# A change to a kernel

A Trainium2 kernel in raw Bass. Each change is traced through the code before it is run; then its result is given, and at the end why.

## The inputs

From the reference program:

~~~python
kernel_name = 'mk_adaln_d2_jaxref_r8_f3b044'
~~~

The reference program's inputs, by name, type and shape:

~~~text
L0_attn_x: float32 [32, 256, 128]
L0_attn_W_qkv: float32 [384, 128]
L0_attn_b_qkv: float32 [384]
L0_attn_W_out: float32 [128, 128]
L0_attn_b_out: float32 [128]
L0_ffn_Wr: float32 [128, 8]
L0_ffn_W1: float32 [8, 128, 512]
L0_ffn_W2: float32 [8, 512, 128]
L0_c: float32 [32, 128]
L0_wmod: float32 [128, 768]
L1_attn_ln_scale: float32 [128]
L1_attn_ln_bias: float32 [128]
L1_attn_wq: float32 [128, 128]
L1_attn_wk: float32 [128, 128]
L1_attn_wv: float32 [128, 128]
L1_ffn_rms_w: float32 [128]
L1_ffn_gate_w: float32 [8, 128]
L1_ffn_W1: float32 [8, 128, 512]
L1_ffn_b1: float32 [8, 512]
L1_ffn_W2: float32 [8, 512, 128]
L1_ffn_b2: float32 [8, 128]
L1_c: float32 [32, 128]
L1_wmod: float32 [128, 768]
~~~

## The kernel

This version passes the check below. Parts that the changes do not touch are left out, as marked.

~~~python
from contextlib import ExitStack
import concourse.bass as bass
from concourse import mybir
F32 = mybir.dt.float32
BF16 = mybir.dt.bfloat16
I32 = mybir.dt.int32
ACT = mybir.ActivationFunctionType
ALU = mybir.AluOpType
AX = mybir.AxisListType
P = 128
B, S, D = 32, 256, 128
NT = S // P
H, HD = 16, 8
HH = H // 2
E, F = 8, 512
FC = F // P
VW = 32
TOK = 256
TAIL = E
PADS = E + TAIL
TOKEN, REV, W0, W1 = range(D, D + 4)
W = D + 4
REGION = B * S + TOK
# ... lines 24 to 40 left out
    def after(self, b, n=None):
        return 2 * self.per + b * self.per + (self.per if n is None else n)
class Transfers:
    def __init__(self, handles, dmas, begun=1):
        self.handles, self.step, self.begun = handles, 16 * dmas, begun
    def __getitem__(self, u):
        return self.handles[u]
    def start(self, eng):
        for h in self.handles:
            for x in h if isinstance(h, list) else [h]:
                eng.sem_inc(x, self.step * self.begun)
    def of(self, k):
        return self.step * (k + 1 + self.begun)
# ... lines 54 to 77 left out
def build(nc, a, out):
    with ExitStack() as ctx:
# ... lines 80 to 151 left out
        h2 = [sb(f"h2{u}", [P, NT, W]) for u in range(2)]
        h3 = [sb(f"h3{u}", [P, NT, W]) for u in range(2)]
# ... lines 154 to 200 left out
        with nc.Block() as block:
# ... lines 202 to 228 left out
            def _(dve):
# ... lines 230 to 238 left out
                for u in range(2):
                    ch.mark(dve.memset(h3[u][:, :, :], 0.0))
# ... lines 241 to 272 left out
        for layer in range(2):
            with nc.cleanup_on_exit():
                attention(nc, layer, locals())
            with nc.cleanup_on_exit():
                experts(nc, layer, locals())
# ... lines 278 to 280 left out
def run_ticks(eng, tick, ch=None, per=0):
    def peeled(i):
        return lambda off: (i + off, (i + off) // 2, (i + off) % 2) if 0 <= i + off < B else None
# ... lines 284 to 288 left out
    with eng.Fori(0, pairs) as k:
        if ch:
            ch.loop(k, 2 * per)
        for i in (DEPTH, DEPTH + 1):
            tick(lambda off: (k * 2 + (i + off), k + (i + off) // 2, (i + off) % 2))
# ... lines 294 to 299 left out
def attention(nc, l, g):
    (X, XR, X1, st, mv, rs, xn, hT, qk, rem, parts, stack, vals, mx, mneg, mrow, probs, heads, rsum, On, OnT, yT,
     st2, mv2, rs2, xn2, front_rows, back_rows, xh, qs_bias, h2, h3, h2T, newt, lg, rt, r1, sel, slot_in, token_ids, run) = (g[n] for n in (
        "X XR X1 st mv rs xn hT qk rem parts stack vals mx mneg mrow probs heads rsum On OnT yT "
        "st2 mv2 rs2 xn2 front_rows back_rows xh qs_bias h2 h3 h2T newt lg rt r1 sel slot_in token_ids run").split())
# ... lines 305 to 352 left out
    with nc.Block() as block:
        @block.sync
        def _(sp):
            def rows_of(view, b):
                return view[bass.ds(b, 1)].rearrange("o p t d -> (o p) t d")
            def mod_of(layer, b, first, n):
                return mod_rows[layer][bass.ds(b, 1), first * D:(first + n) * D]\
# ... lines 360 to 434 left out
        def _(pool):
# ... lines 436 to 454 left out
            def residual_base(b, k, u):
                def row(n, x):
                    return x[:, n:n + 1, :].broadcast_to([P, NT, D])
                pool.wait_ge(xn_ready.handle, xn_ready.after(b))
                pool.wait_ge(base_out[u], base_out.of(k - 1))
                h = xh[u][:, :, :]
                ch.link(pool.tensor_tensor(h, xn[u][:, :, :], row(0, lnrow), ALU.mult))
                ch.link(pool.tensor_tensor(h, h, row(1, lnrow), ALU.add))
                ch.link(pool.tensor_tensor(h, h, row(GA, front_rows[u]), ALU.mult))
                pool.tensor_tensor(h, h, X[u][:, :, :], ALU.add).then_inc(base_ready.handle, 1)
            def modulate(b, k, u):
                pool.wait_ge(xn2_ready.handle, xn2_ready.after(b))
                pool.wait_ge(back_in[u], back_in.of(k))
                pool.wait_ge(scattered.handle, scattered.after(b - 2))
                ch.link(pool.tensor_tensor(h2[u][:, :, 0:D], xn2[:, :, :],
                                           back_rows[u][:, CB - GA:CB - GA + 1, :].broadcast_to([P, NT, D]), ALU.mult))
                pool.tensor_tensor(h2[u][:, :, 0:D], h2[u][:, :, 0:D],
                                   back_rows[u][:, SB - GA:SB - GA + 1, :].broadcast_to([P, NT, D]), ALU.add)\
                    .then_inc(h2_ready.handle, 1)
            def scatter(b, k, u):
                pool.wait_ge(slots_ready.handle, slots_ready.after(b))
                ch.apart()
                for c in range(n_choice):
                    for t in range(NT):
                        pool.indirect_dma_start(gathered[l], bass.IndirectOffsetOnAxis(ap=slot_in[u][:, c, t:t + 1], axis=0),
                                                (h3 if l else h2)[u][:, t, :], None).then_inc(scat_out[u], 16)
            def scatter_done(b, k, u):
                pool.wait_ge(scat_out[u], scat_out.of(k))
                pool.sem_inc(scattered.handle, 1)
            def tick(at):
                if l and at(2):
# ... lines 486 to 495 stand in the diff
                    modulate(*at(-2))
                if at(-3):
                    scatter_done(*at(-3))
            run_ticks(pool, tick, ch, 10 if l else 5)
        @block.scalar
        def _(act):
            start(act, rsqrt, h_ready, v_ready, onT_read, y_read, rsqrt2, h2T_read, w_exp, mT_read, b_exp, o_read, qk_f32)
            if l == 1:
                start(act, h_rsqrt, rms_rsqrt)
            ch = Chain(act, act_order)
            act.preload_act_table_set("natural_log_exp_and_others")
            def rsqrt_of(b, var, dst, ready, sig):
                act.wait_ge(ready.handle, ready.after(b))
                ch.link(act.activation(dst, var, ACT.Ln))
                act.activation(dst, dst, ACT.Exp, scale=-0.5).then_inc(sig.handle, 1)
            def first_rsqrt(b, k, u):
                rsqrt_of(b, mv[u][:, :, 1], rs[u][:, :], stats, rsqrt)
            def inner_rsqrt(b, k, u):
                rsqrt_of(b, mv[u][:, :, 1], rs[u][:, :], h_stats, h_rsqrt)
            def second_rsqrt(b, k, u):
                rsqrt_of(b, mv2[:, :, 1], rs2[:, :], stats2, rsqrt2)
            def rms_rsqrt_of(b, k, u):
                rsqrt_of(b, mv2[:, :, 1], rs2[:, :], rms_stats, rms_rsqrt)
            def first_h(b, k, u):
                act.wait_ge(xn_T.handle, xn_T.after(b))
                act.wait_ge(v_proj.handle, v_proj.after(b - 2))
                act.activation(hT[u][:, :], M0[:, 0:S], ACT.Identity,
                               bias=ln_cols[:, 1:2] if l else mod[:, SA, bass.ds(b, 1)],
                               scale=ln_cols[:, 0:1] if l else mod[:, CA, bass.ds(b, 1)]).then_inc(h_ready.handle, 1)
            def read_qk(b, k, u):
                act.wait_ge(qk_proj.handle, qk_proj.after(b))
# ... lines 527 to 544 left out
                act.wait_ge(m_in[1 - u][half], m_in.of(k - 1 + u))
                act.activation(mrow[half][:, :], M0b[0:2 * HH, 2 * S:3 * S], ACT.Copy).then_inc(mT_read.handle, 1)
            def exps(b, k, u, c):
                act.wait_ge(b_scores.handle, b_scores.after(b, c + 1))
                g4 = c // 2
                act.wait_ge(pv.handle, pv.after(b, g4 - 1) if g4 >= 2 else pv.after(b - 1, g4 + 3))
                act.activation(probs[c % 4][:, :, :, :], Bp[c % 2][:, :, :, :], ACT.Exp,
                               scale=EXP_SCALE[l][c // 4]).then_inc(b_exp.handle, 1)
            def head_sums(b, k, u, g):
                act.wait_ge(pv.handle, pv.after(b, g + 1))
                act.wait_ge(o_T.handle, o_T.after(b, g - 1) if g >= 2 else o_T.after(b - 1, g + 3))
                act.activation(heads[g % 2][:, :], M1[:, 0:S], ACT.Copy).then_inc(o_read.handle, 1)
            def read_on(b, k, u):
                act.wait_ge(on_T.handle, on_T.after(b))
                act.activation(OnT[:, :], M0[:, 0:S], ACT.Copy).then_inc(onT_read.handle, 1)
            def read_y(b, k, u):
                act.wait_ge(y_proj.handle, y_proj.after(b))
                act.activation(yT[:, :], M0[:, S:2 * S], ACT.Identity, bias=gob[:, bass.ds(b, 1)],
                               scale=mod[:, GA, bass.ds(b, 1)]).then_inc(y_read.handle, 1)
            def second_h(b, k, u):
                act.wait_ge(h2_T.handle, h2_T.after(b))
                if l:
                    act.activation(h2T[:, :], M0[:, 0:S], ACT.Identity, scale=ln_cols[:, 2:3]).then_inc(h2T_read.handle, 1)
                else:
                    act.activation(h2T[:, :], M0[:, 0:S], ACT.Copy).then_inc(h2T_read.handle, 1)
            def weights(b, k, u):
                act.wait_ge(w_den.handle, w_den.after(b))
                if l:
                    act.activation(rt[:, 4, :, :], rt[:, 3, :, :], ACT.Exp).then_inc(w_exp.handle, 1)
                else:
                    act.activation(r1[:, 5, :], r1[:, 4, :], ACT.Exp).then_inc(w_exp.handle, 1)
            def tick(at):
# ... lines 577 to 610 stand in the diff
                if at(-1):
                    head_sums(*at(-1), 1)
# ... lines 613 to 628 stand in the diff
            start(dve, stats, xn_ready, x1_ready, stats2, xn2_ready, logits_read, slots_ready, pos_read,
                  sel_ready, w_den, a_max, o_norm, m_split)
            if l == 1:
                start(dve, h_rows, h_stats, rms_stats, h3_ready)
            ch = Chain(dve, dve_order)
            if l == 1:
                ch.link(dve.tensor_copy(run[:, :], region_row[:, :]))
            def aggregate(st, mv):
                ch.settle_apart()
                for t in range(NT):
                    ch.mark(dve.bn_aggr(mv[:, t, :], st[:, t, :]))
                ch.settle()
            def moments(x, st, mv, sig, eps=EPS[l]):
                for t in range(NT):
                    ch.mark(dve.bn_stats(st[:, t, :], x[:, t, :]))
                aggregate(st, mv)
                dve.tensor_scalar(mv[:, :, 1], mv[:, :, 1], eps, None, ALU.add).then_inc(sig.handle, 1)
            def newton(mv, rs):
                n = newt
                ch.link(dve.tensor_tensor(n[:, 0, :], mv[:, :, 1], rs[:, :], ALU.mult))
                ch.link(dve.scalar_tensor_tensor(out=n[:, 1, :], in0=n[:, 0, :], scalar=-0.5, in1=rs[:, :],
                                                 op0=ALU.mult, op1=ALU.mult))
                ch.link(dve.scalar_tensor_tensor(out=n[:, 2, :], in0=n[:, 1, :], scalar=1.5, in1=rs[:, :],
                                                 op0=ALU.add, op1=ALU.mult))
            def normed(x, mv, rs, dst, sig):
                newton(mv, rs)
                n = newt
                for t in range(NT):
                    ins = dve.tensor_scalar(dst[:, t, :], x[:, t, :], mv[:, t, 0:1], n[:, 2, t:t + 1],
                                            ALU.subtract, ALU.mult)
                    if t < NT - 1:
                        ch.mark(ins)
                ch.settle()
                ins.then_inc(sig.handle, 1)
            def first_stats(b, k, u):
                dve.wait_ge(x_in[u], x_in.of(k))
                moments(X[u], st, mv[u], stats)
            def first_norm(b, k, u):
                dve.wait_ge(rsqrt.handle, rsqrt.after(b))
                dve.wait_ge(xn_T.handle, xn_T.after(b - 2))
                normed(X[u], mv[u], rs[u], xn[u], xn_ready)
            def added_stats(b, k, u):
                dve.wait_ge(x2_ready.handle, x2_ready.after(b))
                moments(X[u], st, mv[u], stats)
            def outer_norm(b, k, u):
                dve.wait_ge(rsqrt.handle, rsqrt.after(b))
# ... lines 675 to 685 stand in the diff
                normed(xn[u], mv[u], rs[u], xn[u], xn_ready)
            def row_max(b, k, u, h):
                dve.wait_ge(a_scores.handle, a_scores.after(b, h + 1))
                if h == 0:
                    dve.wait_ge(m_split.handle, m_split.after(b - 2))
                dve.tensor_reduce(mx[u][:, h, :], A[h % 2][:, :, :], AX.X, ALU.max).then_inc(a_max.handle, 1)
            def split_max(b, k, u, half):
                dve.wait_ge(a_max.handle, a_max.after(b, HH * (half + 1)))
                dve.wait_ge(m_T.handle, m_T.after(b - 1, half + 1))
                v = mx[u][:, HH * half:HH * half + HH, :].rearrange("p h t -> p t h")
                ch.link(dve.tensor_scalar(mneg[:, half, :, 0, :], v, -1.0, None, ALU.mult))
                dve.scalar_tensor_tensor(out=mneg[:, half, :, 1, :], in0=v, scalar=-1.0, in1=mneg[:, half, :, 0, :],
                                         op0=ALU.mult, op1=ALU.subtract).then_inc(m_split.handle, 1)
            def normalise(b, k, u, g):
                dve.wait_ge(o_T.handle, o_T.after(b, g + 1))
                if g == 0:
                    if l:
                        dve.wait_ge(x1_ready.handle, x1_ready.after(b - 2))
                    else:
                        dve.wait_ge(on_T.handle, on_T.after(b - 2))
                dve.wait_ge(o_norm.handle, o_norm.after(b, g) if g else o_norm.after(b - 1))
                o = M1[:, S:2 * S].rearrange("p (t j w) -> p t j w", t=NT, j=4)
                ch.link(dve.reciprocal(rsum[:, :, :], o[:, :, :, HD]))
                dst = On[u][:, :, 4 * g:4 * g + 4, :] if l == 0 else \
                    On[u][:, :, :, :].rearrange("p t (h f) d -> p t f h d", f=2)[:, :, g // 2, 4 * (g % 2):4 * (g % 2) + 4, :]
                dve.tensor_tensor(dst, o[:, :, :, 0:HD],
                                  rsum[:, :, :].unsqueeze(3).broadcast_to([P, NT, 4, HD]), ALU.mult)\
                    .then_inc(o_norm.handle, 1)
            def residual(b, k, u):
                dve.wait_ge(back_in[u], back_in.of(k))
                dve.wait_ge(x1_out[u], x1_out.of(k - 1))
                if l:
                    dve.wait_ge(o_norm.handle, o_norm.after(b))
                    ch.link(dve.tensor_tensor(X1[u][:, :, :], On[u][:, :, :, :].rearrange("p t h d -> p t (h d)"),
                                              back_rows[u][:, 0:1, :].broadcast_to([P, NT, D]), ALU.mult))
                    dve.tensor_tensor(X1[u][:, :, :], X1[u][:, :, :], XR[u][:, :, :], ALU.add).then_inc(x1_ready.handle, 1)
                else:
                    dve.wait_ge(y_T.handle, y_T.after(b))
                    dve.tensor_tensor(X1[u][:, :, :], XR[u][:, :, :], M0[:, 0:S].rearrange("p (t d) -> p t d", t=NT),
                                      ALU.add).then_inc(x1_ready.handle, 1)
            def second_stats(b, k, u):
                dve.wait_ge(x1_ready.handle, x1_ready.after(b))
                moments(X1[u], st2, mv2, stats2)
            def second_norm(b, k, u):
                dve.wait_ge(rsqrt2.handle, rsqrt2.after(b))
                dve.wait_ge(h2_ready.handle, h2_ready.after(b - 1))
                normed(X1[u], mv2, rs2, xn2, xn2_ready)
            def rms_moments(b, k, u):
                dve.wait_ge(h2_ready.handle, h2_ready.after(b))
                for t in range(NT):
                    ch.mark(dve.bn_stats(st2[:, t, :], h2[u][:, t, 0:D]))
                aggregate(st2, mv2)
                ch.link(dve.tensor_tensor(mv2[:, :, 0], mv2[:, :, 0], mv2[:, :, 0], ALU.mult))
                dve.scalar_tensor_tensor(out=mv2[:, :, 1], in0=mv2[:, :, 1], scalar=EPS_IN, in1=mv2[:, :, 0],
                                         op0=ALU.add, op1=ALU.add).then_inc(rms_stats.handle, 1)
            def rms_norm(b, k, u):
                dve.wait_ge(rms_rsqrt.handle, rms_rsqrt.after(b))
                newton(mv2, rs2)
                dve.wait_ge(scattered.handle, scattered.after(b - 2))
                ch.mark(dve.tensor_scalar(h3[u][:, 0, 0:D], h2[u][:, 0, 0:D], newt[:, 2, 0:1], None, ALU.mult))
                ch.settle()
                dve.tensor_scalar(h3[u][:, 1, 0:D], h2[u][:, 1, 0:D], newt[:, 2, 1:2], None, ALU.mult)\
                    .then_inc(h3_ready.handle, 1)
            def first_of(src, top, eq, cand, idx, dst):
                ch.link(dve.tensor_reduce(top, src, AX.X, ALU.max))
                ch.link(dve.tensor_tensor(eq, src, top.unsqueeze(2).broadcast_to([P, NT, E]), ALU.is_equal))
                ch.link(dve.tensor_tensor(cand, eq, rev_iota[:, :, :], ALU.mult))
                ch.link(dve.tensor_reduce(idx, cand, AX.X, ALU.max))
                ch.link(dve.tensor_tensor(dst, rev_iota[:, :, :], idx.unsqueeze(2).broadcast_to([P, NT, E]),
                                          ALU.is_equal))
            def choose_first(b, k, u):
                row = (h3 if l else h2)[u]
                dve.wait_ge(logits.handle, logits.after(b))
                dve.tensor_copy(lg[:, :, :], M0[:, LG:LG + NT * E].rearrange("p (t e) -> p t e", t=NT))\
                    .then_inc(logits_read.handle, 1)
                dve.wait_ge(scattered.handle, scattered.after(b - 2))
                ch.mark(dve.tensor_scalar(row[:, :, TOKEN], token_ids[:, bass.ds(b, 1), :].rearrange("p o t -> p (o t)"),
                                          1.0, None, ALU.mult))
                dve.wait_ge(logits_read.handle, logits_read.after(b))
                first_of(lg[:, :, :], r1[:, 0, :], rt[:, 0, :, :], rt[:, 1, :, :], row[:, :, REV], rt[:, 2, :, :])
                if l:
                    dve.wait_ge(pos.handle, pos.after(b - 1))
                    dve.tensor_copy(sel[:, :, :], rt[:, 2, :, :]).then_inc(sel_ready.handle, 1)
                    dve.tensor_tensor(rt[:, 3, :, :], lg[:, :, :], r1[:, 0, :].unsqueeze(2).broadcast_to([P, NT, E]),
                                      ALU.subtract).then_inc(w_den.handle, 1)
            def choose_second(b, k, u):
                ch.link(dve.scalar_tensor_tensor(out=rt[:, 3, :, :], in0=rt[:, 2, :, :], scalar=-BIG, in1=lg[:, :, :],
                                                 op0=ALU.mult, op1=ALU.add))
                first_of(rt[:, 3, :, :], r1[:, 2, :], rt[:, 0, :, :], rt[:, 1, :, :], r1[:, 3, :], rt[:, 4, :, :])
                dve.wait_ge(pos.handle, pos.after(b - 1))
                dve.tensor_tensor(sel[:, :, :], rt[:, 2, :, :], rt[:, 4, :, :], ALU.add).then_inc(sel_ready.handle, 1)
                dve.tensor_tensor(r1[:, 4, :], r1[:, 2, :], r1[:, 0, :], ALU.subtract).then_inc(w_den.handle, 1)
            def weigh_choices(b, k, u):
                row = (h3 if l else h2)[u]
                dve.wait_ge(w_exp.handle, w_exp.after(b))
                if l:
                    ch.link(dve.tensor_reduce(r1[:, 6, :], rt[:, 4, :, :], AX.X, ALU.add))
                    ch.mark(dve.reciprocal(row[:, :, W0], r1[:, 6, :]))
                else:
                    ch.link(dve.tensor_scalar(r1[:, 6, :], r1[:, 5, :], 1.0, None, ALU.add))
                    ch.link(dve.reciprocal(row[:, :, W0], r1[:, 6, :]))
                    ch.mark(dve.tensor_tensor(row[:, :, W1], r1[:, 5, :], row[:, :, W0], ALU.mult))
            def place(b, k, u):
                dve.wait_ge(pos.handle, pos.after(b))
                ch.settle()
                ch.link(dve.tensor_tensor(rt[:, 5, :, :], M0[:, PS:PS + NT * E].rearrange("p (t e) -> p t e", t=NT),
                                          run[:, :].unsqueeze(1).broadcast_to([P, NT, E]), ALU.add))
                dve.tensor_tensor(run[:, :], run[:, :], M0[:, PS + NT * E:PS + NT * E + E], ALU.add)\
                    .then_inc(pos_read.handle, 1)
                for c in range(n_choice):
                    ch.link(dve.tensor_tensor(rt[:, 6 + c, :, :], rt[:, 2 + 2 * c, :, :], rt[:, 5, :, :], ALU.mult))
                for c in range(n_choice):
                    ch.mark(dve.tensor_reduce(r1[:, 8 + c, :], rt[:, 6 + c, :, :], AX.X, ALU.add))
                ch.settle()
                dve.wait_ge(pos_read.handle, pos_read.after(b))
                dve.tensor_copy(slot_in[u][:, 0:n_choice, :], r1[:, 8:8 + n_choice, :]).then_inc(slots_ready.handle, 1)
            def tick(at):
                def maxima(first, n):
# ... lines 804 to 869 stand in the diff
            start(pe, xn_T, qk_proj, v_proj, on_T, y_proj, y_T, h2_T, logits, pos, a_scores, m_T, b_scores, pv, o_T)
            def turn(tiles, ready, b, sig):
                pe.wait_ge(ready.handle, ready.after(b))
                for t in range(NT):
                    ins = pe.transpose(M0[:, t * P:(t + 1) * P], tiles[t], ident[:, :])
                ins.then_inc(sig.handle, 1)
            def by_tile(x):
                return [x[:, t, 0:D] for t in range(NT)]
            def turn_h2(b, k, u):
                turn(by_tile((h3 if l else h2)[u]), h3_ready if l else h2_ready, b, h2_T)
            def project_qk(b, k, u):
                pe.wait_ge(h_ready.handle, h_ready.after(b))
                pe.matmul(M0[:, 0:S], wq[:, l, :], hT[u][:, :], start=True, stop=True)
                pe.matmul(M0[:, S:2 * S], wk[:, l, :], hT[u][:, :], start=True, stop=True).then_inc(qk_proj.handle, 1)
            def project_v(b, k, u):
                for t in range(NT):
                    ins = pe.matmul(M0[:, t * P:(t + 1) * P], hT[u][:, t * P:(t + 1) * P], wv[:, l, :],
                                    start=True, stop=True)
                ins.then_inc(v_proj.handle, 1)
            def scores_a(b, k, u, h):
                if h % HH == 0:
                    pe.wait_ge(stack_in[u][h // HH], stack_in.of(k))
                pe.wait_ge(a_max.handle, a_max.after(b, h - 1) if h >= 2 else a_max.after(b - 1, H + h - 1))
                n = MROW if l == 0 else LIN
                for t in range(NT):
                    ins = pe.matmul(A[h % 2][:, t, :], stack[u][0:n, h, 0, t * P:(t + 1) * P],
                                    stack[u][0:n, h, 1, :], start=True, stop=(l == 1))
                    if l == 0:
                        ins = pe.matmul(A[h % 2][:, t, t * P:(t + 1) * P], slope_ident[:, h % HH, :],
                                        dist[:, t, :], start=False, stop=True)
                ins.then_inc(a_scores.handle, 1)
# ... lines 901 to 919 left out
            def weigh(b, k, u, g):
                if g == 0:
                    pe.wait_ge(v_ready.handle, v_ready.after(b))
                pe.wait_ge(b_exp.handle, b_exp.after(b, 2 * g + 2))
                pe.wait_ge(o_norm.handle, o_norm.after(b, g) if g else o_norm.after(b - 1))
                for t in range(NT):
                    for j in range(4):
                        ins = pe.matmul(M1[VW * j:VW * j + VW, 0:S], vals[u][:, t, 4 * g + j, :],
                                        probs[(2 * g + j // 2) % 4][:, j % 2, t, :],
                                        start=(t == 0), stop=(t == NT - 1), tile_position=(0, VW * j))
                ins.then_inc(pv.handle, 1)
            def turn_heads(b, k, u, g):
                pe.wait_ge(o_read.handle, o_read.after(b, g + 1))
                for t in range(NT):
                    ins = pe.transpose(M1[:, S + t * P:S + (t + 1) * P], heads[g % 2][:, t * P:(t + 1) * P], ident[:, :])
                ins.then_inc(o_T.handle, 1)
            def project_out(b, k, u):
                pe.wait_ge(onT_read.handle, onT_read.after(b))
                pe.matmul(M0[:, S:2 * S], wo[:, :], OnT[:, :], start=True, stop=True).then_inc(y_proj.handle, 1)
            def gate(b, k, u):
                pe.wait_ge(h2T_read.handle, h2T_read.after(b))
                for t in range(NT):
                    ins = pe.matmul(M0[:, LG + t * E:LG + (t + 1) * E], h2T[:, t * P:(t + 1) * P], gate_w[:, l, :],
                                    start=True, stop=True)
                ins.then_inc(logits.handle, 1)
            def count(b, k, u):
                pe.wait_ge(sel_ready.handle, sel_ready.after(b))
                pe.matmul(M0[:, PS:PS + E], before_tri[:, :], sel[:, 0, :], start=True, stop=True)
                pe.matmul(M0[:, PS + E:PS + 2 * E], before_tri[:, :], sel[:, 1, :], start=True, stop=False)
                pe.matmul(M0[:, PS + E:PS + 2 * E], ones_b[:, :], sel[:, 0, :], start=False, stop=True)
                pe.matmul(M0[:, PS + 2 * E:PS + 3 * E], ones_b[:, :], sel[:, 0, :], start=True, stop=False)
                pe.matmul(M0[:, PS + 2 * E:PS + 3 * E], ones_b[:, :], sel[:, 1, :], start=False, stop=True)\
                    .then_inc(pos.handle, 1)
            def tick(at):
                def a_pass(*hs):
                    if at(0):
                        for h in hs:
                            scores_a(*at(0), h)
                def m0_read(*uses):
                    for sig, off, *n in uses:
                        if at(off):
                            pe.wait_ge(sig.handle, sig.after(at(off)[0], *n))
                            return
# ... lines 963 to 980 stand in the diff
                chunk(1)
                if at(-2):
                    turn_heads(*at(-2), 3)
                a_pass(4)
                if at(-1):
                    m0_read((logits_read, -3), (qk_f32, 1))
                    turn_max(*at(-1), 1)
                a_pass(5)
                chunk(2)
                if at(0):
                    m0_read((mT_read, -1, 2), (qk_f32, 1))
                    project_v(*at(0))
                if at(-1):
                    weigh(*at(-1), 0)
                a_pass(6, 7)
                if at(-2) and l == 0:
                    m0_read((v_ready, 0), (mT_read, -1, 2), (logits_read, -3))
                    turn([On[at(-2)[2]][:, t, :, :].rearrange("p h d -> p (h d)") for t in range(NT)], o_norm, at(-2)[0], on_T)
                chunk(3)
                if at(-1):
                    turn_heads(*at(-1), 0)
                a_pass(8)
                if at(-2) and l == 0:
                    project_out(*at(-2))
                a_pass(9)
                chunk(4)
                if at(-3):
                    m0_read(*[(y_read, -2)] * (l == 0), (v_ready, 0), (mT_read, -1, 2))
                    count(*at(-3))
                if at(-1):
                    weigh(*at(-1), 1)
                a_pass(10)
                if at(-2) and l == 0:
                    m0_read((pos_read, -3))
                    turn([yT[:, t * P:(t + 1) * P] for t in range(NT)], y_read, at(-2)[0], y_T)
                a_pass(11)
                chunk(5)
                if at(0):
                    m0_read(*[(x1_ready, -2)] * (l == 0), (pos_read, -3), (v_ready, 0))
                    turn_max(*at(0), 0)
# ... lines 1021 to 1033 stand in the diff
            run_ticks(pe, tick)
def experts(nc, l, g):
    (ident, ones_row, a, region_row, tile_iota, run, run_i, cnt_i, n_tiles, tile_base, reached, tile_tab,
     tile_e, tile_row, tile_rev, first_choice, row_weight, row_dest, w1, w2, b1, b2, w1s, xt, xtT, hid, yt, A, Bp,
     M0, M1, ln_cols, gathered, expert_out) = (g[n] for n in (
        "ident ones_row a region_row tile_iota run run_i cnt_i n_tiles tile_base reached tile_tab "
        "tile_e tile_row tile_rev first_choice row_weight row_dest w1 w2 b1 b2 w1s xt xtT hid yt A Bp "
        "M0 M1 ln_cols gathered expert_out").split())
    slots = SLOTS[l]
    pairs = slots // 2
    def sem(name):
        return nc.alloc_semaphore(f"L{l}_{name}")
    def signals(*names):
        return [Signal(sem(n), 1) for n in names]
    run_ready, table_ready = sem("run_ready"), sem("table_ready")
    zeroed = sem("slack_zeroed")
    xt_in = Transfers([sem(f"xt_in{u}") for u in range(2)], 1)
    yt_out = Transfers([sem(f"yt_out{u}") for u in range(2)], NT, 0)
    xt_T, xtT_ready, w1_staged, routed, first, hidden, second, y_done, scattered = signals(
        "xt_T", "xtT_ready", "w1_staged", "routed", "first_products", "hidden", "second_products", "y_done", "y_scattered")
    dve_order, pool_order = sem("tiles_dve_order"), sem("tiles_pool_order")
    def tile(k, n):
        return k * 2 + n, k + n // 2, n % 2
    with nc.Block() as block:
        @block.sync
        def _(sp):
            xt_in.start(sp)
            pads = a["pads"].rearrange("(j r) w -> j r w", r=TOK)
            sp.dma_start(gathered[l][E * REGION:E * REGION + TAIL * TOK, :], a["pads"][E * TOK:PADS * TOK, :]).then_inc(zeroed, 16)
            sp.wait_ge(run_ready, 1)
            for e in range(E):
                r = sp.value_load(run_i[0:1, e:e + 1], min_val=e * REGION, max_val=(e + 1) * REGION - TOK)
# ... lines 1066 to 1069 left out
            def load_tile(s, k, u):
                row = sp.value_load(tile_row[0:1, bass.ds(s, 1)], min_val=0, max_val=E * REGION + (TAIL - 1) * TOK)
                sp.wait_ge(xt_T.handle, xt_T.after(s - 2))
                sp.wait_ge(routed.handle, routed.after(s - 2))
                sp.dma_start(xt[u][:, :, :], gathered[l][bass.ds(row, TOK), :].rearrange("(t p) d -> p t d", p=P))\
# ... lines 1075 to 1097 left out
        def _(dve):
# ... lines 1099 to 1155 left out
            def read_y(s, k, u):
                dve.wait_ge(second.handle, second.after(s))
                dve.wait_ge(scattered.handle, scattered.after(s - 2))
                dve.wait_ge(routed.handle, routed.after(s))
                ch.settle()
                for t in range(NT):
                    ins = dve.tensor_scalar(yt[u][:, t, :], A[u][:, t, 0:D], row_weight[u][:, 0, t:t + 1], None, ALU.mult)
                    if t < NT - 1:
                        ch.link(ins)
                ins.then_inc(y_done.handle, 1)
# ... lines 1166 to 1168 left out
            def pair(k, more):
                read_y(*tile(k, 0))
                if more:
                    ahead(k, 2)
                read_y(*tile(k, 1))
# ... lines 1174 to 1375 left out
~~~

## The check

Each version is built for the chip and then run in the instruction-level simulator with its race detector on. The run must end, and the outputs must be finite and agree with the reference within bounds. A version can fail by a data race, a semaphore race, a deadlock, NaN or inf, wrong values, a read of memory that it has not written, or a refusal by the build. The simulator fills memory that was never written with NaN and refuses most reads of bytes that still belong to an earlier tile. The race detector takes semaphore waits and drains, with what follows from them, as order. Queue order serves between TensorE's matmuls and transposes, except in the row-tile case below; on another engine it does not order a compute instruction's write after an earlier compute instruction's read, whatever the distance. It also counts as data races, when nothing orders them, two engines on one PSUM bank and 32-partition quadrant, reads included; two matmuls from different row tiles of one tiling mode into one bank and quadrant; and two Pool instructions in which different Q7 cores both read or both write the same 16 partitions, the cores being counted from each operand's start partition. A wait on an engine's compute instruction covers its earlier compute instructions. Most reads of SBUF or PSUM bytes last written under another tensor's name are refused, padding included.

## Change 1, to the kernel above

~~~diff
--- before.py
+++ after.py
@@ -486,10 +486,10 @@
                     add_experts(*at(2))
                 if at(1):
                     split_qk(*at(1))
+                if l and at(1):
+                    residual_base(*at(1))
                 if l and at(-2):
                     modulate(*at(-2))
-                if l and at(1):
-                    residual_base(*at(1))
                 if at(-3):
                     scatter(*at(-3))
                 if at(-2) and l == 0:
@@ -577,34 +577,30 @@
                 def chunk(c):
                     if at(-1):
                         exps(*at(-1), c)
-                if at(-3):
-                    second_h(*at(-3))
+                def layer(n, step, off):
+                    if l == n and at(off):
+                        step(*at(off))
                 chunk(0)
                 if at(-2):
                     head_sums(*at(-2), 3)
+                if at(-3):
+                    second_h(*at(-3))
                 if at(1):
                     read_qk(*at(1))
+                if at(2):
+                    first_rsqrt(*at(2))
                 chunk(1)
                 if at(-1):
                     max_rows(*at(-1), 1)
-                if at(2) and l:
-                    first_rsqrt(*at(2))
                 chunk(2)
                 if at(0):
                     values(*at(0))
                 if at(-1):
                     head_sums(*at(-1), 0)
-                if at(-2) and l:
-                    second_rsqrt(*at(-2))
-                if at(2) and l == 0:
-                    first_rsqrt(*at(2))
-                if at(-2) and l == 0:
-                    read_on(*at(-2))
+                layer(0, read_on, -2)
                 chunk(3)
-                if at(2) and l:
-                    inner_rsqrt(*at(2))
-                if at(-2) and l == 0:
-                    read_y(*at(-2))
+                layer(0, read_y, -2)
+                layer(1, second_rsqrt, -2)
                 if at(-3):
                     weights(*at(-3))
                 chunk(4)
@@ -613,16 +609,15 @@
                 chunk(5)
                 if at(0):
                     max_rows(*at(0), 0)
-                if at(-2) and l == 0:
-                    second_rsqrt(*at(-2))
-                if at(-2) and l:
-                    rms_rsqrt_of(*at(-2))
+                layer(0, second_rsqrt, -2)
+                layer(1, inner_rsqrt, 2)
+                layer(1, rms_rsqrt_of, -2)
+                chunk(6)
+                if at(-1):
+                    head_sums(*at(-1), 2)
+                chunk(7)
                 if at(2):
                     first_h(*at(2))
-                chunk(6)
-                if at(-1):
-                    head_sums(*at(-1), 2)
-                chunk(7)
             run_ticks(act, tick, ch, 5 if l else 3)
         @block.vector
         def _(dve):
@@ -675,11 +670,13 @@
                 dve.wait_ge(xn_T.handle, xn_T.after(b - 2))
                 dve.wait_ge(base_ready.handle, base_ready.after(b - 2))
                 normed(X[u], mv[u], rs[u], xn[u], h_rows)
+            def modulate_rows(b, k, u):
                 dve.wait_ge(h_rows.handle, h_rows.after(b))
                 ch.link(dve.tensor_tensor(xn[u][:, :, :], xn[u][:, :, :],
                                           front_rows[u][:, CA:CA + 1, :].broadcast_to([P, NT, D]), ALU.mult))
                 ch.link(dve.tensor_tensor(xn[u][:, :, :], xn[u][:, :, :],
                                           front_rows[u][:, SA:SA + 1, :].broadcast_to([P, NT, D]), ALU.add))
+            def inner_stats(b, k, u):
                 moments(xn[u], st, mv[u], h_stats, EPS_IN)
             def inner_norm(b, k, u):
                 dve.wait_ge(h_rsqrt.handle, h_rsqrt.after(b))
@@ -804,66 +801,58 @@
                     if at(0):
                         for h in range(first, first + n):
                             row_max(*at(0), h)
+                def layer(n, step, off):
+                    if l == n and at(off):
+                        step(*at(off))
                 if at(-1):
                     split_max(*at(-1), 1)
                 maxima(0, 1)
                 if at(-2):
                     normalise(*at(-2), 2)
                 maxima(1, 1)
+                layer(0, first_stats, 2)
+                layer(1, added_stats, 2)
                 maxima(2, 2)
-                if l and at(2):
-                    added_stats(*at(2))
-                if at(-3):
-                    choose_first(*at(-3))
+                layer(0, first_norm, 2)
+                layer(1, outer_norm, 2)
                 maxima(4, 1)
                 if at(-2):
                     normalise(*at(-2), 3)
-                if at(-2) and l:
-                    residual(*at(-2))
+                layer(1, residual, -2)
                 maxima(5, 1)
-                if at(-3) and l == 0:
-                    choose_second(*at(-3))
-                if at(-2) and l:
-                    second_stats(*at(-2))
+                if at(-3):
+                    choose_first(*at(-3))
                 maxima(6, 1)
-                if at(2):
-                    if l:
-                        outer_norm(*at(2))
-                    else:
-                        first_stats(*at(2))
+                layer(0, choose_second, -3)
+                layer(1, second_stats, -2)
                 maxima(7, 1)
                 if at(0):
                     split_max(*at(0), 0)
                 maxima(8, 1)
                 if at(-1):
                     normalise(*at(-1), 0)
-                if at(-2) and l:
-                    second_norm(*at(-2))
+                layer(1, modulate_rows, 2)
                 maxima(9, 1)
                 if at(-3):
                     weigh_choices(*at(-3))
+                layer(1, second_norm, -2)
+                maxima(10, 1)
+                if at(-3):
                     place(*at(-3))
-                if at(2):
-                    if l:
-                        inner_norm(*at(2))
-                    else:
-                        first_norm(*at(2))
-                maxima(10, 1)
-                if at(-2) and l == 0:
-                    residual(*at(-2))
-                    second_stats(*at(-2))
                 maxima(11, 1)
-                if at(-2) and l:
-                    rms_moments(*at(-2))
+                layer(1, inner_stats, 2)
+                layer(0, residual, -2)
+                layer(0, second_stats, -2)
                 maxima(12, 1)
                 if at(-1):
                     normalise(*at(-1), 1)
-                if at(-2) and l == 0:
-                    second_norm(*at(-2))
+                layer(1, rms_moments, -2)
                 maxima(13, 1)
-                if at(-2) and l:
-                    rms_norm(*at(-2))
-                maxima(14, 2)
+                layer(0, second_norm, -2)
+                layer(1, inner_norm, 2)
+                maxima(14, 1)
+                layer(1, rms_norm, -2)
+                maxima(15, 1)
             run_ticks(dve, tick, ch, DVE_MARKS[l])
         @block.tensor
         def _(pe):
@@ -963,18 +952,18 @@
                 def chunk(c):
                     if at(-1):
                         scores_b(*at(-1), c)
-                a_pass(0)
+                a_pass(0, 1)
+                chunk(0)
+                if at(-2):
+                    weigh(*at(-2), 3)
                 if at(-3):
                     m0_read((h_ready, 1), (mT_read, -1, 1), (mT_read, -2, 2))
                     turn_h2(*at(-3))
-                a_pass(1)
-                chunk(0)
-                if at(-2):
-                    weigh(*at(-2), 3)
+                a_pass(2)
                 if at(1):
                     m0_read((h2T_read, -3))
                     project_qk(*at(1))
-                a_pass(2, 3)
+                a_pass(3)
                 if at(-3):
                     m0_read((qk_f32, 1))
                     gate(*at(-3))
@@ -1021,13 +1010,13 @@
                 if at(-1):
                     turn_heads(*at(-1), 1)
                 a_pass(12, 13)
+                chunk(6)
+                if at(-1):
+                    weigh(*at(-1), 2)
+                a_pass(14, 15)
                 if at(2):
                     m0_read((mT_read, 0, 1), (qk_f32, 1))
                     turn(by_tile(xn[at(2)[2]]), xn_ready, at(2)[0], xn_T)
-                chunk(6)
-                if at(-1):
-                    weigh(*at(-1), 2)
-                a_pass(14, 15)
                 chunk(7)
                 if at(-1):
                     turn_heads(*at(-1), 2)
~~~

### Trace

1. The diff, in order.
 - Pool tick: `residual_base` (xh, xn, X) now precedes `modulate` (h2, back_rows); layer 1 only.
 - ACT tick: `second_h` moves behind `chunk(0)` and `head_sums(-2, 3)`; `first_rsqrt` moves behind `read_qk`; `second_rsqrt` and `inner_rsqrt` move later; `first_h` moves to the end. Touches M0, h2T, rs, rs2, hT and the signals h2T_read, rsqrt, rsqrt2, h_rsqrt, h_ready.
 - DVE functions: the old `outer_norm` is split into `outer_norm`, `modulate_rows`, `inner_stats` (xn, front_rows, st, mv).
 - DVE tick: `first_stats`, `first_norm` move early; `choose_first` moves from after `maxima(2, 2)` to after `maxima(5, 1)`; `weigh_choices` and `place` are separated by `maxima(10, 1)`; layer-1 steps respaced. Touches logits_read, M0 columns LG and PS, newt, st.
 - PE tick, first hunk: `turn_h2` goes behind `chunk(0)` and `weigh(-2, 3)`; a_pass becomes (0, 1), (2), (3).
 - PE tick, second hunk: the `xn` turn goes behind `chunk(6)`, `weigh(-1, 2)`, `a_pass(14, 15)`.

2. Pool. `residual_base` waits on xn_ready for b and `base_out`; `modulate` waits on xn2_ready, back_in and scattered. Neither writes what the other reads (xh against h2), so the swap leaves no new pair of bytes. Its chain uses `ch.link` within each. Could `residual_base` be held by something that needs `modulate`? xn_ready for at(1) comes from `inner_norm`, which ran in the previous tick on DVE. No circle is seen there.

3. Order of M0 uses on PE. Before: turn_h2, project_qk, gate, turn_max(-1, 1), project_v, On turn, project_out, count, yT turn, turn_max(0, 0), xn turn. After: the same sequence; only the other matmuls around it moved. So each `m0_read` still names the reader of the use just before it: `turn_h2` waits `(h_ready, 1)`, whose at(1) is the previous tick's at(2), the block that was turned last. PSUM overlap on M0 between PE and its readers stays closed by these waits.

4. The start of the tick across PE and ACT. PE: `chunk(0)`, `weigh(-2, 3)`, then `turn_h2`, `a_pass(2)`, `project_qk`, which waits `(h2T_read, -3)`. ACT: exps chunk 0, `head_sums(-2, 3)` (needs pv of weigh 3, already issued before `turn_h2`), then `second_h`, which raises h2T_read. Does ACT need anything PE issues after project_qk before second_h? exps chunk 0 needs `b_scores.after(b, 1)`, from chunk 0, issued earlier. So this wait is met.

5. `first_norm` in layer 0 now stands after `maxima(2, 2)`, so after row_max 3. It waits rsqrt for at(2); ACT gives that in `first_rsqrt`, behind `read_qk(at(1))`, which waits qk_proj from PE behind `a_pass(2)`. `first_stats` feeding it stands after row_max 1. PE reaches project_qk without needing first_norm. No circle. Its `newt` writes come after linked steps of later DVE work, and a wait on an engine's compute instruction covers its earlier compute instructions.

6. `choose_first` moved. Its first lines: `dve.wait_ge(logits.handle, logits.after(b))`, then the copy from M0 columns LG with `.then_inc(logits_read.handle, 1)`. It is the only printed writer of logits_read apart from the start value. Who waits for it? PE, after `a_pass(4)`:
 `m0_read((logits_read, -3), (qk_f32, 1))` then `turn_max(*at(-1), 1)`, then `a_pass(5)`.
 The loop in `m0_read` takes the first use whose `at(off)` holds, so with at(-3) present PE waits `logits_read.after(at(-3)[0])`, the count including this tick's choose_first.
 Question: can DVE reach choose_first while PE stands there? On DVE the new order is `maxima(4, 1)`, normalise(-2, 3), residual in layer 1, `maxima(5, 1)`, `choose_first`. `maxima(5, 1)` runs row_max with h = 5, which waits `a_scores.after(b, 6)`, the sixth score of this block.

7. Run by hand in layer 0 with real numbers. `a_scores` gets one increment at the end of each `scores_a`.
 - Tick i = 0: at(-3) is None, so no choose_first; PE takes no logits_read wait, and at(-1) is None so turn_max is skipped.
 - Ticks 1, 2: at(-1) holds, at(-3) does not; m0_read falls through to `(qk_f32, 1)`. PE goes on to a_pass(5).
 - Tick 3: at(-3) is block 0, at(-1) block 2, at(0) block 3. PE issues scores 0 to 4 of block 3, gate for block 0, then waits for logits_read of block 0. DVE does row_max 0 to 4 and normalise(1, 3), then row_max 5, waiting for the sixth increment of block 3. That increment comes from `a_pass(5)`, behind PE's wait. DVE's choose_first(0) is behind its own row_max 5 wait.
 Each queue blocks on the other. Before the change choose_first stood after row_max 3, whose scores 2 and 3 precede gate on PE, so the circle was not there.

8. Can anything open it? normalise(-2, 3) needs turn_heads(-2, 3), issued before a_pass(4), so DVE does reach row_max 5. An earlier a_scores excess cannot serve: `scores_a` for the sixth head also waits on a_max, and each block's count is used up by its own sixteen row_max steps. DVE and PE each issue waits in their own stream, so no later choose_first passes a blocked row_max; the Trainium skill's TensorE page lets PE pull only LDWEIGHTS ahead of in-flight matmuls, and the MATMULs themselves stay in program order. Whether tick 3 is peeled or in the loop does not matter, since both forms call the same tick.

9. Other places, briefly. `weigh_choices` to `place` with row_max 10 between: place waits pos and settles the marks, and `count` on PE comes before a_pass(10), so row_max 10 is not a circle by itself. yT's `m0_read((pos_read, -3))` stands after a_pass(10) and before a_pass(11); place stands after row_max 10 and before row_max 11, so that wait is met. `modulate_rows` and `inner_stats` keep `h_rows` and the links in order. `first_h` at the end serves the next tick's turn_h2 wait, and PE does not need it earlier in the tick.

10. Weighing: the logits_read circle of steps 6 and 7 holds on every schedule, in the fourth tick of layer 0. No race or bad read shows in the ticks before it. The forecast is that PE and DVE wait on each other for ever, so the run does not end.

Verdict before the run: it deadlocks (chance of passing: 3 in 100).

### Result

The version deadlocked.

~~~text
DeadlockException: Deadlock detected!
simulate(): machine quiescent with 7 timeline(s) still parked — deadlock:
  Core 0: PE waits for DVE, DVE waits for PE.
  The program has branches, so an instruction said to be still to come may never run.
  Core 0: PE is stuck at I-12396 (FusedRegOps, just before kernel.py:893): L0_logits_read (Sem135) is 2 and must be >= 3. DVE I-1988 (TensorCopy, kernel.py:756) would add 1, but comes 1 instruction after I-1986, where DVE is stuck; 7 more instructions would add to it.
  Core 0: DVE is stuck at I-1986 (TensorReduce, kernel.py:688): L0_a_scores (Sem163) is 85 and must be >= 86. PE I-3761 (Matmult, kernel.py:887) adds 1 on each pass of its loop, and PE is stuck in that loop at I-12396; 79 more instructions would add to it.
  Core 0: PL is stuck at I-628 (EventSemaphore, just before kernel.py:479): L0_slots_ready (Sem136) is 2 and must be >= 3. DVE I-2121 (TensorCopy, kernel.py:798) would add 1, but comes 65 instructions after I-1986, where DVE is stuck; 7 more instructions would add to it.
  Core 0: SP is stuck at I-357 (DMACopy, kernel.py:392): L0_mT_read (Sem151) is 9 and must be >= 10. ACT I-1090 (Activation, kernel.py:546) would add 1, but comes 1 instruction after I-12363, where ACT is stuck; 10 more instructions would add to it.
  Core 0: ACT is stuck at I-12363 (FusedRegOps, just before kernel.py:546): L0_m_T (Sem164) is 9 and must be >= 10. PE I-3863 (Matmult, kernel.py:893) would add 1, but comes 2 instructions after I-12396, where PE is stuck; 10 more instructions would add to it.
~~~

## Trying a fix

Steps 6 and 7 found this circle: PE needs L0_logits_read at 3 (it is 2), DVE needs L0_a_scores at 86 (it is 85). Here `choose_first` is moved before `maxima(5, 1)`; placed ahead of `residual` too, it also avoids layer 1's back_in and x1_out waits.

~~~diff
--- before.py
+++ after.py
@@ -819,8 +819,8 @@
                 if at(-2):
                     normalise(*at(-2), 3)
+                if at(-3):
+                    choose_first(*at(-3))
                 layer(1, residual, -2)
                 maxima(5, 1)
-                if at(-3):
-                    choose_first(*at(-3))
                 maxima(6, 1)
                 layer(0, choose_second, -3)
~~~

Before `choose_first`, DVE now needs only score 4 and turn_heads(-2, 3), both issued ahead of PE's logits_read wait, and gate is ahead of it too. The wait should therefore be met in both layers. Link and mark totals stay the same. The risk is a fault that the early stop hid: later spacing in the tick, or layer 1, where some SP waits and the chain helper are not printed. The printed waits show no second circle. Chance of passing: 84 in 100.

The patched version passed the check.

The run confirms that the circle is gone and that no second fault fails this check; the patched version was not run on a chip. The patch cures the fault. It gives up `choose_first` after row_max 5, and layer 1's `residual` now follows it. Whether that second move was needed rests on left-out SP lines and was not tested alone. "DVE now needs only score 4 and turn_heads(-2, 3)" is too narrow: `first_norm` ahead of it also waits for rsqrt.

## Why change 1 failed

The rule comes from the order of waits in the code: an increment that releases one engine must not stand behind a wait for work that this engine issues only after the release. In the starting kernel `choose_first` followed `maxima(2, 2)`, whose scores PE issues before `gate`, so the copy was reached. The debugging page of the Trainium skill lists an unsatisfiable set of semaphore waits as a cause of hangs, so a chip would likely hang too (not run).

The trace in hindsight. The forecast of a deadlock was right. Steps 6 and 7 decided it, and the message names their pair of waits, with blocks 0 and 3.

Step 8 is false in "each block's count is used up by its own sixteen row_max steps": `wait_ge` takes nothing from the semaphore. `a_scores` is 85 against 86 because block 3 has had five scores.

Step 10 is false in "in the fourth tick of layer 0". The printed `peeled` gives block 0 at offset 2 only for i = -2, so the ticks begin before i = 0. The blocks in the message give i = 3, which is therefore later than the fourth tick.

The patched version keeps the other moves, so the doubts on Pool, `first_norm`, `place` and `first_h` are settled for this check.

To carry over. When a step that signals another engine is moved later on its own queue, check that none of the waits now ahead of it needs, directly or through further engines, work that is issued only after a wait for that signal.
